# A change to a kernel

A Trainium2 kernel in Tile. Each change is traced through the code before it is run; then its result is given, and at the end why.

## The inputs

From the reference program:

~~~python
kernel_name = 'mk_macaron_d2_jaxref_r8_f7df9a'
~~~

The reference program's inputs, by name, type and shape:

~~~text
L0_attn_x: float32 [2, 1024, 256]
L0_attn_ln1_g: float32 [256]
L0_attn_ln1_b: float32 [256]
L0_attn_ln2_g: float32 [256]
L0_attn_ln2_b: float32 [256]
L0_attn_tm_decay: float32 [256]
L0_attn_tm_first: float32 [256]
L0_attn_tm_mk: float32 [1, 1, 256]
L0_attn_tm_mv: float32 [1, 1, 256]
L0_attn_tm_mr: float32 [1, 1, 256]
L0_attn_Wk: float32 [256, 256]
L0_attn_Wv: float32 [256, 256]
L0_attn_Wr: float32 [256, 256]
L0_attn_Wo: float32 [256, 256]
L0_attn_cm_mk: float32 [1, 1, 256]
L0_attn_cm_mr: float32 [1, 1, 256]
L0_attn_Wkey: float32 [1024, 256]
L0_attn_Wval: float32 [256, 1024]
L0_attn_Wcr: float32 [256, 256]
L0_ffn_gate_w: float32 [256, 8]
L0_ffn_w_gate: float32 [8, 256, 176]
L0_ffn_w_up: float32 [8, 256, 176]
L0_ffn_w_down: float32 [8, 176, 256]
L0_ffn_sw_gate: float32 [256, 352]
L0_ffn_sw_up: float32 [256, 352]
L0_ffn_sw_down: float32 [352, 256]
L1_attn_W_in: float32 [768, 256]
L1_attn_b_in: float32 [768]
L1_attn_W_out: float32 [256, 256]
L1_attn_b_out: float32 [256]
L1_ffn_gate_w: float32 [256, 32]
L1_ffn_wg: float32 [32, 256, 96]
L1_ffn_wu: float32 [32, 256, 96]
L1_ffn_wd: float32 [32, 96, 256]
L1_ffn_sg: float32 [256, 192]
L1_ffn_su: float32 [256, 192]
L1_ffn_sd: float32 [192, 256]
~~~

## The kernel

This version passes the check below. Parts that the changes do not touch are left out, as marked.

~~~python
from contextlib import ExitStack, contextmanager
import concourse.bass as bass
import concourse.tile as tile
from concourse import mybir
from concourse._compat import with_exitstack
from concourse.masks import make_identity, make_upper_triangular
F32 = mybir.dt.float32
I32 = mybir.dt.int32
AF = mybir.ActivationFunctionType
ALU = mybir.AluOpType
AX = mybir.AxisListType
P = 128
D = 256
DC = D // P
BATCH, SEQ = 2, 1024
NTOK = BATCH * SEQ
NT = NTOK // P
BT = 4
TB = BT * P
NB = NTOK // TB
TPB = SEQ // P
EPS = 1e-5
ROT = D // 2
FF = 4 * D
MOE = {
# ... lines 26 to 28 left out
def moe_blocks(m, tiles=NT):
    return (tiles * P * m["K"] + m["E"] * (P - 1)) // P
SURE = {"L0": moe_blocks(MOE["L0"]), "L1": 68}
ENGINES = (
# ... lines 33 to 38 left out
def macaron_kernel(ctx: ExitStack, tc: tile.TileContext, a: dict, out: bass.AP):
    nc = tc.nc
    ctx.enter_context(tc.block(schedule_with_timeline_sim=True))
    const = ctx.enter_context(tc.tile_pool(name="const", bufs=1))
    xpool = ctx.enter_context(tc.tile_pool(name="x", bufs=1))
    work = ctx.enter_context(tc.tile_pool(name="work", bufs=2))
    small = ctx.enter_context(tc.tile_pool(name="small", bufs=2))
    back = ctx.enter_context(tc.tile_pool(name="back", bufs=2))
    psum = ctx.enter_context(
        tc.tile_pool(name="psum", bufs=2, space=bass.MemoryType.PSUM)
    )
    def bank(tag, name):
        return psum.tile([P, TB], F32, tag=tag, name=name)
    ident = const.tile([P, P], F32, name="ident")
    make_identity(nc, ident)
    eps = const.tile([P, 1], F32, name="eps")
    nc.gpsimd.memset(eps, EPS)
    ones = const.tile([P, 1], F32, name="ones")
    nc.gpsimd.memset(ones, 1.0)
    SYNC = mybir.DependencyInfo(mybir.DependencyClass.Sync, mybir.DependencyReason.DATA)
    row128 = const.tile([P, P], F32, name="row128")
    with tc.tile_pool(name="numbers", bufs=1) as pool:
        numbers = pool.tile([P, P], I32, name="numbers")
# ... lines 62 to 64 left out
    before = const.tile([P, P], F32, name="before")
    make_upper_triangular(nc, before, 1.0, diag=False)
    every = const.tile([P, P], F32, name="every")
    nc.gpsimd.memset(every, 1.0)
    before128 = const.tile([P, 32], F32, name="before128")
    nc.vector.tensor_scalar(before128, before[:, 0:32], float(P), None, ALU.mult)
    upto128 = const.tile([P, 32], F32, name="upto128")
# ... lines 72 to 74 left out
    behind128 = const.tile([P, 32], F32, name="behind128")
    nc.vector.tensor_scalar(behind128, upto128, -1.0, float(P), ALU.mult, ALU.add)
    own128 = const.tile([P, 32], F32, name="own128")
    nc.vector.tensor_scalar(own128, ident[:, 0:32], float(P), None, ALU.mult)
    others128 = const.tile([P, 32], F32, name="others128")
    nc.vector.tensor_scalar(others128, own128, -1.0, float(P), ALU.mult, ALU.add)
    x = []
    for t in range(NT):
        xt = xpool.tile([P, D], F32, name=f"x{t}")
        x.append(xt)
    def load_x(b):
        for t in range(BT * b, BT * b + BT):
            nc.sync.dma_start(out=x[t], in_=a["x"][t * P : (t + 1) * P, :])
    def load_square(pool, name):
        rows, cols = a[name].shape
        w = pool.tile([P, rows // P, cols], F32, name=f"w_{name}")
        nc.sync.dma_start(out=w, in_=a[name].rearrange("(c p) o -> p c o", p=P))
        return w
    def statistics(src, n, name):
        mv = small.tile([P, n, 2], F32, tag="mv", name=f"mv_{name}", bufs=4)
        for i in range(n):
            st = small.tile([P, 6], F32, tag="st", name=f"st_{name}_{i}", bufs=4)
            nc.vector.bn_stats(st, src[i])
            nc.vector.bn_aggr(mv[:, i, :], st)
        rstd = small.tile([P, n], F32, tag="rstd", name=f"rstd_{name}", bufs=4)
        nc.scalar.activation(rstd, mv[:, :, 1], AF.Sqrt, bias=eps)
        nc.vector.reciprocal(rstd, rstd)
        shift = small.tile([P, n], F32, tag="shift", name=f"shift_{name}", bufs=4)
        nc.vector.scalar_tensor_tensor(shift, mv[:, :, 0], -1.0, rstd, ALU.mult, ALU.mult)
        return rstd, shift
    def normalize(src, dst, n, name):
        rstd, shift = statistics(src, n, name)
        for i in range(n):
            if i % 2:
                nc.scalar.activation(
                    dst[i], src[i], AF.Identity, bias=shift[:, i : i + 1], scale=rstd[:, i : i + 1]
                )
            else:
                nc.vector.tensor_scalar(
                    dst[i], src[i], rstd[:, i : i + 1], shift[:, i : i + 1], ALU.mult, ALU.add
                )
        return rstd, shift
    def transposed(src, c, name):
        pt = bank("pt", f"pt_{name}_{c}")
        for i in range(BT):
            nc.tensor.transpose(
                pt[:, i * P : (i + 1) * P], src[i][:, c * P : (c + 1) * P], ident
            )
        return pt
    def quad(pool, tag, name, bufs=None):
        t = pool.tile([P, BT, D], F32, tag=tag, name=name, bufs=bufs)
        return [t[:, i, :] for i in range(BT)]
    def route(w, lg, name, taken=None, comb=None):
        E, K = w["E"], w["K"]
        S = E + 8 - K
        s = small.tile([P, BT, S], F32, tag="s", name=f"s_{name}")
        nc.vector.memset(s, -1.0)
        sc = s[:, :, 0:E]
        if K == 2:
            mx = small.tile([P, BT], F32, tag="mx", name=f"mx_{name}")
# ... lines 135 to 139 left out
            tot = small.tile([P, BT], F32, tag="tot", name=f"tot_{name}")
# ... lines 141 to 144 left out
            )
        else:
            nc.scalar.activation(sc, lg, AF.Sigmoid)
        m8 = small.tile([P, BT, 8], F32, tag="m8", name=f"m8_{name}")
# ... lines 149 to 151 left out
        rest = small.tile([P, BT, S], F32, tag="rest", name=f"rest_{name}")
        for i in range(BT):
            nc.vector.match_replace(rest[:, i, :], m8[:, i, :], s[:, i, :], -2.0)
        if taken is None:
            taken = small.tile([P, BT, E], F32, tag="taken", name=f"taken_{name}")
        nc.vector.tensor_scalar(taken, rest[:, :, 0:E], -1.5, None, ALU.is_lt)
        if comb is None:
            comb = small.tile([P, BT, E], F32, tag="comb", name=f"comb_{name}")
# ... lines 160 to 162 left out
        else:
            tot = small.tile([P, BT], F32, tag="tot", name=f"tot_{name}")
# ... lines 165 to 171 left out
    def sparse_tiles(pool, layer):
        m = MOE[layer]
        E, H = m["E"], m["H"]
        C = -(-H // P)
        HP = H // C
        SH = 2 * H
        SU = -(-4 * H // TB)
        SC = -(-SH // P)
        rows = [(r, min(P, SH - r)) for r in range(0, SH, P)] if SH % P > 64 else [
            (k * (SH // SC), SH // SC) for k in range(SC)
        ]
        return dict(
            m,
            C=C,
            HP=HP,
            SH=SH,
            SU=SU,
            rows=rows,
            gu=pool.tile([P, DC, E, 2, H], F32, name=f"{layer}gu"),
            sgu=pool.tile([P, DC, SU, 2, SH // SU], F32, name=f"{layer}sgu"),
            sdown=pool.tile([P, SC, D], F32, name=f"{layer}sdown"),
            router=pool.tile([P, DC, E], F32, name=f"{layer}router"),
        )
    def load_sparse(w, layer, down_pool, pieces, after_first=None):
# ... lines 196 to 198 left out
        SH, SU, H, E = w["SH"], w["SU"], w["H"], w["E"]
        if down_pool is not None:
            w["down"] = down_pool.tile([w["HP"], E, w["C"], D], F32, name=f"{layer}down")
# ... lines 202 to 209 left out
        for k, (r, m) in enumerate(w["rows"]):
            nc.sync.dma_start(
                out=w["sdown"][0:m, k, :], in_=a[f"{layer}_down"][r : r + m, :]
            )
        if after_first is not None:
            after_first()
        step = E // pieces
        for lo in range(0, E, step):
            cols = slice(SH + lo * H, SH + (lo + step) * H)
            for z, k in enumerate(("gate", "up")):
                for c in range(DC):
# ... lines 221 to 225 left out
                    )
            if down_pool is not None:
                load_down(w, layer, lo, step)
    def load_down(w, layer, lo, n):
        cols = slice(w["SH"] + lo * w["H"], w["SH"] + (lo + n) * w["H"])
        nc.sync.dma_start(
            out=w["down"][:, lo : lo + n, :, :],
            in_=a[f"{layer}_down"][cols, :].rearrange(
                "(e c p) d -> p e c d", c=w["C"], p=w["HP"]
            ),
        )
    def fill_slots(xs, n, behind=None):
        zero = const.tile([P, D], F32, tag="zero", name=f"zero_{n}")
        nc.gpsimd.memset(zero, 0.0)
        d = nc.sync.dma_start(
            out=xs.rearrange("(n p) d -> p n d", p=P),
            in_=zero.unsqueeze(1).to_broadcast([P, n, D]),
        )
        if behind is not None:
            tc.add_manual_dep(d.ins, behind.name, SYNC, reason="not beside the blocks' loads")
    BLOCK = {"L0": 2.45, "L1": 1.41}
    SHARED = {"L0": 4.0, "L1": 4.8}
    CALL = 1.27
    still = const.tile([P, 96], F32, name="still")
    class Clock:
        now = pool = 0.0
        last = None
        block = {}
        threads = []
        calls = 0
        def called(self, d):
            self.last = d.ins
            self.pool = max(self.pool, self.now) + CALL
            self.calls += 1
            if self.calls % 3 == 0:
                for _ in range(5):
                    with tc.issue_after(self.last):
                        self.last = nc.gpsimd.memset(still, 0.0).ins
        def call(self, rank):
            yield self.pool + 0.01 * rank
            while self.pool > self.now:
                yield self.pool + 0.01 * rank
        def forget(self):
            self.last = None
            self.block.clear()
        def did(self, **kinds):
            for k, d in kinds.items():
                self.block[k] = d.ins
        def run(self, us):
            self.end = self.now + us
            while True:
                t = min(self.threads, default=None, key=lambda t: (t[0], t[1]))
                if t is None or t[0] > self.end:
                    break
                self.now = max(self.now, t[0])
                try:
                    t[0] = next(t[2])
                except StopIteration:
                    self.threads.remove(t)
            self.now = self.end
        def spent(self, us, gap):
            self.end += us
            return self.now + gap
        def begin(self, rank, thread):
            self.threads.append([self.now, rank, thread])
    clock = Clock()
    @contextmanager
    def in_turn():
        if clock.last is None:
            yield
        else:
            with tc.issue_after(clock.last):
                yield
    @contextmanager
    def behind_blocks():
        with ExitStack() as st:
            for d in clock.block.values():
                st.enter_context(tc.issue_after(d))
            yield
    HT = NT // 2
    QK = 3
    WHO = 4
    XB = 5
    def sparse_moe(layer, w, name, x, xs, ys, moe, given=None, out=None, bufs=2):
        E, K, H, C, HP = (w[k] for k in ("E", "K", "H", "C", "HP"))
        SH, SU, rows = w["SH"], w["SU"], w["rows"]
        NT = len(x)
        NB = NT // BT
        NBLK, sure = moe_blocks(w, NT), SURE[layer]
        first = [moe_blocks(w, BT * (g + 1)) for g in range(NB)]
        taken = moe.tile([P, NT, E], F32, tag="taken", name=f"taken_{name}", bufs=bufs)
        comb = moe.tile([P, NT, E], F32, tag="comb", name=f"comb_{name}", bufs=bufs)
        slot = moe.tile([P, NT, E], F32, tag="slot", name=f"slot_{name}", bufs=bufs)
        top = back.tile([P, NT, 8], F32, tag="top", name=f"top_{name}", bufs=2)
        idx = back.tile([P, NT, K], I32, tag="idx", name=f"idx_{name}", bufs=3)
        wk = back.tile([P, NT, K], F32, tag="wk", name=f"wk_{name}", bufs=2)
        who = moe.tile([1, P], I32, tag="who", name=f"who_{name}", bufs=bufs)
        used = moe.tile([1, 1], I32, tag="used", name=f"used_{name}", bufs=bufs)
        xn, xT = {}, {}
        if given is not None:
            xn[0], xT[0] = given
        scattered, stored, groups = [], [], []
        home = {"pool": moe}
        def places(t):
            h, i = divmod(t, HT)
            if h not in xn:
                pool = home["pool"]
                xn[h] = pool.tile([P, HT, D], F32, tag="xn", name=f"xn_{name}_{h}", bufs=2)
                xT[h] = pool.tile([P, DC, SEQ], F32, tag="xT", name=f"xTs_{name}_{h}", bufs=2)
            return xn[h], xT[h], i
        sent = {}
        def features_of(b, xb, xbT, o, sub):
            normalize(x[BT * b : BT * b + BT], xb, BT, sub)
            for c in range(DC):
                nc.scalar.copy(xbT[:, c, o * P : o * P + TB], transposed(xb, c, sub))
# ... lines 341 to 358 left out
        def plan(g):
# ... lines 360 to 366 left out
            count = small.tile([E, 1], F32, tag="count", name=f"count_{sub}", bufs=2)
            if g == 0:
                nc.vector.tensor_copy(count, pc[0:E, 0:1])
            else:
                nc.vector.tensor_tensor(count, pc[0:E, 0:1], groups[-1]["count"], ALU.add)
            over = small.tile([E, hi], F32, tag="over", name=f"over_{sub}")
            nc.vector.tensor_scalar(over, steps128[0:E, 0:hi], count, None, ALU.is_lt)
            cum = small.tile([E, 1], F32, tag="cum", name=f"cum_{sub}", bufs=5)
            nc.vector.tensor_reduce(cum, over, AX.X, ALU.add)
            own = cum
            if g > 0:
                own = small.tile([E, 1], F32, tag="own", name=f"own_{sub}", bufs=2)
                nc.vector.tensor_tensor(own, cum, groups[-1]["cum"], ALU.subtract)
            pr = bank("py", f"rank_{sub}")[:, 0 : BT * E].rearrange("p (t e) -> p t e", e=E)
            nc.tensor.matmul(pr, before, taken[:, lo:hi, :], start=True, stop=False)
            for t in range(BT - 1):
                nc.tensor.matmul(
                    pr[:, t + 1 : BT, :],
                    every,
                    taken[:, lo + t : lo + t + 1, :].to_broadcast([P, BT - 1 - t, E]),
                    start=False,
                    stop=False,
                )
            more, by = (own, before128) if g == 0 else (groups[-1]["count"], ident)
            nc.tensor.matmul(
                pr,
                more.to_broadcast([E, P]),
                by[0:E, 0:E].unsqueeze(1).to_broadcast([E, BT, E]),
                start=False,
                stop=True,
            )
            pb = bank("pt", f"far_{sub}")
            sums = [((own, before128),)]
            if g > 0:
                past = groups[-1]["cum"]
                sums = [((past, others128), (own, before128)), ((past, own128),), ((own, ident),)]
            for z, terms in enumerate(sums):
                for k, (v, m) in enumerate(terms):
                    nc.tensor.matmul(
# ... lines 406 to 408 left out
                        start=(k == 0),
                        stop=(k == len(terms) - 1),
                    )
            far = small.tile([P, 3, E], F32, tag="far", name=f"far_{sub}", bufs=2)
            n = len(sums)
            nc.vector.tensor_copy(
                far[:, 0:n, :], pb[:, 0 : n * E].rearrange("p (z e) -> p z e", e=E)
            )
            sl, tk = slot[:, lo:hi, :], taken[:, lo:hi, :]
            if g == 0:
                open_ = far[:, 0, :]
                nc.vector.scalar_tensor_tensor(sl, pr, 1.0, tk, ALU.add, ALU.mult)
            else:
                def wide(v):
                    return v.unsqueeze(1).to_broadcast([P, BT, E])
                was = groups[-1]["open"]
                step = small.tile([P, 2, E], F32, tag="step", name=f"step_{sub}", bufs=2)
                nc.vector.tensor_tensor(step[:, 0, :], far[:, 0, :], was, ALU.subtract)
# ... lines 427 to 430 left out
                nc.vector.tensor_tensor(sl, sl, tk, ALU.mult)
                open_ = step[:, 1, :]
                if g < NB - 1:
                    nc.vector.scalar_tensor_tensor(
                        open_, far[:, 2, :], 0.5, step[:, 0, :], ALU.is_gt, ALU.mult
                    )
                    nc.vector.tensor_tensor(open_, open_, was, ALU.add)
            for t in range(lo, hi):
                nc.vector.max(top[:, t, :], slot[:, t, :])
            nc.vector.tensor_scalar(idx[:, lo:hi, :], top[:, lo:hi, 0:K], -1.0, None, ALU.add)
            groups.append(dict(count=count, cum=cum, open=open_))
        def scatter(g, rank=0):
            for t in range(BT * g, BT * g + BT):
                for k in range(K):
                    yield from clock.call(rank)
                    with in_turn():
                        d = nc.gpsimd.indirect_dma_start(
                            out=xs,
                            out_offset=bass.IndirectOffsetOnAxis(
# ... lines 450 to 455 left out
                    tc.declare_no_dep(
                        d.ins, group=f"slots_{name}", reason="a slot is one pair's"
                    )
                    tc.add_to_no_dep_group(f"slots_{name}", d.ins)
                    scattered.append(d.ins)
        def owners():
            pc = bank("pt", f"ends_{name}")
            for g in range(NB):
                terms = [(upto128, groups[g]["cum"])]
                if g > 0:
                    terms.append((behind128, groups[g - 1]["cum"]))
                for k, (m, v) in enumerate(terms):
                    nc.tensor.matmul(
# ... lines 469 to 478 left out
            ends = small.tile([E, NB], F32, tag="ends", name=f"ends_{name}")
            nc.vector.tensor_copy(ends, pc[0:E, 0:NB])
            passed = small.tile([E, NB, P], F32, tag="passed", name=f"passed_{name}", bufs=1)
# ... lines 482 to 490 left out
            whole = small.tile([1, P], F32, tag="whole", name=f"whole_{name}", bufs=1)
# ... lines 492 to 498 left out
        def weights(h):
            ts = slice(HT * h, HT * h + HT)
            for k in range(K):
                same = moe.tile(
                    [P, HT, E], F32, tag="same", name=f"same_{name}_{h}_{k}", bufs=1
                )
                nc.vector.tensor_tensor(
                    same,
                    slot[:, ts, :],
                    top[:, ts, k : k + 1].to_broadcast([P, HT, E]),
                    ALU.is_equal,
                )
# ... lines 511 to 513 left out
        def part_of(t):
            parts[t] += 1
            if out is not None and parts[t] == 2:
                nc.sync.dma_start(out=out[t * P : (t + 1) * P, :], in_=x[t])
        def gates(dst, pg, width, sub):
            g = work.tile([P, width], F32, tag="g", name=f"g_{sub}", bufs=4)
            nc.scalar.activation(g, pg[:, 0:width], AF.Silu)
            nc.vector.tensor_tensor(dst, g, pg[:, width : 2 * width], ALU.mult)
        def shared_hidden(t):
            h = work.tile([P, SH], F32, tag="h", name=f"h_{name}_{t}")
            _, xbT, i = places(t)
            W = SH // SU
            for u in range(SU):
                pg = bank("pa" if u % 2 == 0 else "pb", f"pg_{name}_{t}_{u}")[:, 0 : 2 * W]
                for c in range(DC):
                    nc.tensor.matmul(
# ... lines 530 to 537 left out
        def turn(h, pieces, sub):
            pt = bank("pt", f"ph_{sub}")
            n = len(pieces)
            hT = work.tile([P, n, P], F32, tag="hT", name=f"hT_{sub}", bufs=3)
            for k, (r, m) in enumerate(pieces):
                nc.tensor.transpose(pt[0:m, k * P : (k + 1) * P], h[:, r : r + m], ident)
            lo = 0
            while lo < n:
                hi = lo
                while hi < n and pieces[hi][1] == pieces[lo][1]:
                    hi += 1
                m = pieces[lo][1]
# ... lines 550 to 553 left out
            return hT
        def shared(t0, t1):
            hs, hTs = {}, {}
            for q in range(t0, t1 + 2):
                if q < t1:
                    hs[q] = shared_hidden(q)
                if t0 <= q - 1 < t1:
                    hTs[q - 1] = turn(hs.pop(q - 1), rows, f"{name}_{q - 1}")
                if q >= t0 + 2:
                    t = q - 2
                    hT = hTs.pop(t)
                    py = bank("py", f"py_{name}_{t}")[:, 0:D]
                    for k, (r, m) in enumerate(rows):
                        nc.tensor.matmul(
# ... lines 568 to 570 left out
                            start=(k == 0),
                            stop=(k == len(rows) - 1),
                        )
                    nc.vector.scalar_tensor_tensor(x[t], py, 0.5, x[t], ALU.mult, ALU.add)
# ... lines 575 to 578 left out
        def fetch(b):
            xb = home["pool"].tile([P, D], F32, tag="xb", name=f"xb_{name}_{b}", bufs=XB)
            d = nc.sync.dma_start(out=xb, in_=xs[b * P : (b + 1) * P, :])
            for s in scattered:
                tc.add_manual_dep(d.ins, s.name, SYNC, reason="all tokens are at their slots")
            xbs[b] = xb
        def features(b):
            xb = xbs.pop(b)
            px = bank("pb", f"px_{name}_{b}")
            for c in range(DC):
                nc.tensor.transpose(
                    px[:, c * P : (c + 1) * P], xb[:, c * P : (c + 1) * P], ident
                )
            xbT = home["pool"].tile([P, DC, P], F32, tag="xbT", name=f"xbT_{name}_{b}", bufs=2)
            nc.scalar.copy(xbT.rearrange("p c t -> p (c t)"), px[:, 0 : DC * P])
            xbTs[b] = xbT
        def look_up(b):
            n = min(WHO, (sure if b < sure else NBLK) - b)
            regs = [nc.tensor.alloc_register(f"who_{name}_{b + i}") for i in range(n)]
            nc.tensor.load(regs, who[0:1, b : b + n])
            for i in range(n):
                ws[b + i] = nc.tensor.snap(regs[i], donate=True, min_val=0, max_val=E - 1)
        def inner(b):
            if b in (0, sure):
                look_up(b)
            xbT = xbTs.pop(b)
            e = ws[b]
            pg = bank("pa", f"pg_{name}_b{b}")[:, 0 : 2 * H]
            for c in range(DC):
# ... lines 608 to 613 left out
                )
            if (b + 1) % WHO == 0 and b + 1 < NBLK and b + 1 != sure:
                look_up(b + 1)
            h = work.tile([P, SH], F32, tag="h", name=f"h_{name}_b{b}")[:, 0:H]
            gates(h, pg, H, f"{name}_b{b}")
            bh[b] = h
        def outward(b):
            hT, e = bhT.pop(b), ws.pop(b)
            py = bank("py", f"py_{name}_b{b}")[:, 0:D]
            for k in range(C):
# ... lines 624 to 630 left out
            yb = home["pool"].tile([P, D], F32, tag="yb", name=f"yb_{name}_{b}", bufs=3)
            clock.did(vector=nc.vector.tensor_copy(yb, py), tensor=mm)
            d = nc.sync.dma_start(out=ys[b * P : (b + 1) * P, :], in_=yb)
            stored.append(d.ins)
        gathered, latest, ready = {}, {}, set()
        def gather(t, k):
            yk = back.tile([P, D], F32, tag="yk", name=f"yk_{name}_{t}_{k}", bufs=8)
            n = first[t // BT]
            with in_turn():
                d = nc.gpsimd.indirect_dma_start(
                    out=yk,
                    out_offset=None,
                    in_=ys[0 : n * P, :],
                    in_offset=bass.IndirectOffsetOnAxis(ap=idx[:, t, k : k + 1], axis=0),
                )
            clock.called(d)
            for s in stored[0:n]:
                tc.add_manual_dep(d.ins, s.name, SYNC, reason="the blocks are done")
            gathered[t, k] = yk
        def add_back(t, k):
            added = nc.vector.scalar_tensor_tensor(
                x[t], gathered.pop((t, k)), wk[:, t, k : k + 1], x[t], ALU.mult, ALU.add
            )
            latest["add"] = added.ins
            if k == K - 1:
                part_of(t)
        def combine(g, rank=0, lag=4):
            pairs = [(t, k) for t in range(BT * g, BT * g + BT) for k in range(K)]
            for n in range(len(pairs) + lag):
                if n < len(pairs):
                    yield from clock.call(rank)
                    gather(*pairs[n])
                else:
                    yield clock.now + 0.8
                if n >= lag:
                    with behind_blocks():
                        add_back(*pairs[n - lag])
        def some(b0, b1):
            for q in range(b0, b1 + 4):
                if q < b1:
                    fetch(q)
                if b0 <= q - 1 < b1:
                    features(q - 1)
                if b0 <= q - 2 < b1:
                    inner(q - 2)
                if b0 <= q - 3 < b1:
                    bhT[q - 3] = turn(bh.pop(q - 3), pieces, f"{name}_b{q - 3}")
                if q >= b0 + 4:
                    outward(q - 4)
                yield
        def blocks():
            g = 0
            for n, _ in enumerate(some(0, sure)):
                if g < NB and n == first[g] + 3:
                    ready.add(g)
                    g += 1
                yield BLOCK[layer]
            if sure < NBLK:
# ... lines 689 to 694 left out
                )
                with tc.If(n > sure):
                    for _ in some(sure, NBLK):
                        pass
# ... lines 699 to 701 left out
        return dict(
# ... lines 703 to 707 left out
            weights=weights,
            shared=shared,
            blocks=blocks,
            combine=combine,
            latest=latest,
            ready=ready,
            groups=NB,
        )
    rw = {}
    def load_rwkv(pool):
        for v in ("ln1_g", "ln1_b", "ln2_g", "ln2_b", "tm_first", "tm_mk", "tm_mv", "tm_mr", "cm_mk", "cm_mr"):
            t = pool.tile([P, DC], F32, name=f"v_{v}")
            with nc.allow_non_contiguous_dma(reason="256 numbers, once"):
                nc.sync.dma_start(out=t, in_=a[v].rearrange("(c p) -> p c", p=P))
            rw[v] = t
            if "_m" in v:
                u = pool.tile([P, DC], F32, name=f"u_{v}")
                nc.vector.tensor_scalar(u, t, -1.0, 1.0, ALU.mult, ALU.add)
                rw[f"1-{v}"] = u
        for m in ("WkT", "WvT", "WrT", "WoT", "WcrT", "WkeyT", "WvalT"):
            rw[m] = load_square(pool, m)
    def shifted(src, g, bias, tag, b, before, name):
        n = quad(rw["in"], "xn", f"n_{name}", bufs=1)
        normalize(src, n, BT, name)
        hT = rw["in" if tag == "h1T" else "pool"].tile(
            [P, DC, TB + 1], F32, tag=tag, name=f"hT_{name}", bufs=2
        )
        if before is None:
            nc.vector.memset(hT[:, :, 0:1], 0.0)
        else:
            nc.vector.tensor_copy(hT[:, :, 0:1], before[:, :, TB : TB + 1])
        for c in range(DC):
# ... lines 740 to 747 left out
    def mixed(hT, v, tag, name):
        o = rw["in" if tag == "mk" else "pool"].tile(
            [P, DC, TB], F32, tag=tag, name=f"{tag}_{name}", bufs=1
        )
        for c in range(DC):
            t = rw["in"].tile([P, TB], F32, tag="mixt", name=f"mixt_{tag}_{name}_{c}", bufs=2)
            nc.scalar.activation(t, hT[:, c, 0:TB], AF.Copy, scale=rw[f"1-{v}"][:, c : c + 1])
            nc.vector.scalar_tensor_tensor(
                o[:, c, :], hT[:, c, 1 : TB + 1], rw[v][:, c : c + 1], t, ALU.mult, ALU.add
            )
        return o
    def across(ps, w, oc, src):
        for c in range(DC):
            nc.tensor.matmul(
                ps,
                w[:, c, oc * P : (oc + 1) * P],
                src[:, c, :],
                start=(c == 0),
                stop=(c == DC - 1),
            )
    def down(ps, src, i, w):
        n = w.shape[1]
        for c in range(n):
            nc.tensor.matmul(
                ps,
                src[:, c, i * P : (i + 1) * P],
                w[:, c, :],
                start=(c == 0),
                stop=(c == n - 1),
            )
    held = {}
    def time_mix_job(b):
        name = f"tm_{b}"
        xb = x[BT * b : BT * b + BT]
        def prep():
            xl = quad(rw["in"], "xl", f"xl_{name}", bufs=3)
            normalize(xb, xl, BT, f"{name}_a")
            before = held[("h", b - 1)] if b * TB % SEQ else None
            held["h", b] = shifted(xl, rw["ln1_g"], rw["ln1_b"], "h1T", b, before, name)
            held["xl", b] = xl
        def main():
# ... lines 789 to 792 left out
            rv = pool.tile([P, DC, TB], F32, tag="rv", name=f"rv_{name}", bufs=1)
            for oc in range(DC):
# ... lines 795 to 800 left out
                ww = pool.tile([P, TB], F32, tag="ww", name=f"ww_{name}_{oc}", bufs=1)
                nc.scalar.activation(ww, pk, AF.Identity, bias=rw["tm_first"][:, oc : oc + 1])
                dp = pool.tile([P, TB], F32, tag="dp", name=f"dp_{name}_{oc}", bufs=1)
                nc.vector.scalar_tensor_tensor(dp, ww, -1e38, ww, ALU.max, ALU.subtract)
                e2 = pool.tile([P, TB], F32, tag="e2", name=f"e2_{name}_{oc}", bufs=1)
                nc.scalar.activation(e2, dp, AF.Exp, scale=-1.0)
                av = pool.tile([P, TB], F32, tag="av", name=f"av_{name}_{oc}", bufs=1)
# ... lines 808 to 810 left out
                sr = pool.tile([P, TB], F32, tag="sr", name=f"sr_{name}_{oc}", bufs=1)
# ... lines 812 to 820 left out
    def channel_mix_job(b):
        name = f"cm_{b}"
        xb = x[BT * b : BT * b + BT]
        def prep():
            before = held[("h2", b - 1)] if b * TB % SEQ else None
            held["h2", b] = shifted(
                held["xl", b], rw["ln2_g"], rw["ln2_b"], "h2T", b, before, name
            )
            for i in range(BT):
                nc.gpsimd.tensor_tensor(xb[i], xb[i], held["xl", b][i], ALU.add)
        def main():
            pool = rw["pool"]
# ... lines 833 to 836 left out
            sk = pool.tile([P, FF // P, TB], F32, tag="sk", name=f"sk_{name}", bufs=1)
# ... lines 838 to 842 left out
            for i in range(BT):
                pr = bank("pb", f"pcr_{name}_{i}")[:, 0:D]
                down(pr, cr, i, rw["WcrT"])
                sr = pool.tile([P, D], F32, tag="csr", name=f"csr_{name}_{i}", bufs=2)
# ... lines 847 to 853 left out
    at = {}
    def load_attention(pool):
        at["WinT"] = load_square(pool, "WinT")
        at["WoutT"] = load_square(pool, "WoutT")
        for k, n in (("b_in", 3 * D), ("b_out", D)):
            at[k] = pool.tile([P, n], F32, name=f"bc_{k}")
            nc.sync.dma_start(out=at[k], in_=a[k].partition_broadcast(P))
        at["turns"] = pool.tile([P, 2, TPB, ROT // 2], F32, name="at_turns")
    def load_turns(moe):
        for t in range(TPB):
            both = moe.tile([P, 2, ROT], F32, tag="turn", name=f"turn_table_{t}", bufs=2)
            for k, table in enumerate(("cos", "sin")):
                nc.sync.dma_start(out=both[:, k, :], in_=a[table][t * P : (t + 1) * P, :])
            nc.vector.tensor_copy(
                at["turns"][:, :, t, :],
                both.rearrange("p k (n two) -> p k n two", two=2)[:, :, :, 1],
            )
    def wait(done):
        while not done():
            yield clock.now + 1.0
    def attend(s, moe, added, result):
        name = f"at_{s}"
        xs = x[TPB * s : TPB * s + TPB]
        xl = moe.tile([P, TPB, D], F32, tag="xn", name=f"axl_{name}", bufs=2)
        xT = moe.tile([P, DC, SEQ], F32, tag="xT", name=f"axT_{name}", bufs=2)
        ss = small.tile([P, TPB], F32, tag="ss", name=f"ss_{name}")
        minus = {}
        def norms(g):
# ... lines 882 to 888 left out
            more = small.tile([P, BT], F32, tag="more", name=f"more_{name}_{g}")
# ... lines 890 to 894 left out
        def tile_of(t):
# ... lines 896 to 906 left out
            qk = moe.tile([P, 2, D], F32, tag="qk", name=f"qk_{name}_{t}", bufs=QK)
# ... lines 908 to 912 left out
            turn = moe.tile([P, 2, ROT], F32, tag="turn", name=f"turn_{name}_{t}", bufs=2)
            pairs = qk.rearrange("p q (n two) -> p q n two", two=2)[:, :, 0 : ROT // 2, :]
            turned = turn.rearrange("p q (n two) -> p q n two", two=2)
            sines = at["turns"][:, 1, t, :].unsqueeze(1).to_broadcast([P, 2, ROT // 2])
            nc.vector.scalar_tensor_tensor(
                turned[:, :, :, 0], pairs[:, :, :, 1], -1.0, sines, ALU.mult, ALU.mult
            )
            nc.vector.tensor_tensor(turned[:, :, :, 1], pairs[:, :, :, 0], sines, ALU.mult)
            nc.vector.tensor_tensor(
                pairs,
                pairs,
                at["turns"][:, 0, t, :].unsqueeze(1).unsqueeze(3).to_broadcast([P, 2, ROT // 2, 2]),
                ALU.mult,
# ... lines 926 to 944 left out
        for g in range(TPB // BT):
            yield from wait(lambda: g in added)
            with behind_blocks():
                norms(g)
            yield clock.now + 8.0
            for t in range(g * BT, (g + 1) * BT):
                with behind_blocks():
                    tile_of(t)
                yield clock.spent(2.6, 4.6)
# ... lines 954 to 956 left out
        wA = moe.tile([P, DC, D], F32, tag="qk", name=f"wA_{name}", bufs=QK)
        pA = bank("pt", f"pA_{name}")
        A = small.tile([P, DC], F32, tag="A", name=f"A_{name}")
# ... lines 960 to 974 left out
        def out_of(t):
            po = bank("py", f"po_{name}_{t}")[:, 0:D]
            down(po, xT, t, wA)
            g, i = divmod(t, BT)
            nc.vector.scalar_tensor_tensor(
                xs[t], po, minus[g][:, i : i + 1], xs[t], ALU.add, ALU.add
            )
        result.update(out_of=out_of, given=(xl, xT))
    def run(jobs, begun):
        for j, (_, main) in enumerate(jobs):
            nxt = jobs[j + 1][0] if j + 1 < len(jobs) and j + 1 >= begun else None
            for n, _ in enumerate(main()):
                if nxt is not None and n == 1:
                    nxt()
                    nxt = None
            if nxt is not None:
                nxt()
    xs, ys = {}, {}
    for k, layer, tiles in (("L0", "L0", NT), ("A", "L1", HT), ("B", "L1", HT)):
        n = moe_blocks(MOE[layer], tiles)
        xs[k] = tc.dram_tile([n * P, D], F32, name=f"xs_{k}")
        ys[k] = tc.dram_tile([n * P, D], F32, name=f"ys_{k}")
    load_x(0)
    l0_stack = ExitStack()
    l0_pool = l0_stack.enter_context(tc.tile_pool(name="l0", bufs=1, side="right"))
    w0 = sparse_tiles(l0_pool, "L0")
    def rest_of_x():
        for b in range(1, NB):
            load_x(b)
        fill_slots(xs["L0"], moe_blocks(MOE["L0"]))
    load_sparse(w0, "L0", l0_pool, 4, after_first=rest_of_x)
    rwkv = [time_mix_job(0)]
    def slots_of(b):
        def slots():
            m0["prep"](b)
            m0["plan"](b)
            every_step(m0["scatter"](b))
        return slots
    for b in range(1, NB):
        rwkv += [time_mix_job(b), channel_mix_job(b - 1)]
    rwkv.append(channel_mix_job(NB - 1))
    def all_of(part):
        for us in part:
            clock.run(us)
    def every_step(part):
        clock.pool = 0.0
        for _ in part:
            clock.pool = 0.0
    def given_rows(m, groups, added, rank=0):
        for g in groups:
            yield from wait(lambda: g in m["ready"])
            yield clock.now + 3.0
            yield from m["combine"](g, rank)
            added.add(g)
    def begin(m):
        for g in range(m["groups"]):
            m["prep"](g)
            m["plan"](g)
            every_step(m["scatter"](g))
        m["owners"]()
    fill = []
    def settle(*done):
        while not all(d() for d in done):
            clock.run(next(fill[0], 0.0) if fill else 1.0)
            while fill and fill[0].gi_frame is None:
                fill.pop(0)
    def filled():
        while fill:
            all_of(fill.pop(0))
    with ExitStack() as rwkv_stack:
        weights = rwkv_stack.enter_context(tc.tile_pool(name="rwkvw", bufs=1))
        rw["in"] = rwkv_stack.enter_context(tc.tile_pool(name="rwkv_in", bufs=1))
        begun = 2
        with tc.tile_pool(name="moe_L0_0", bufs=1) as pool:
            m = sparse_moe("L0", w0, "L0_0", x, xs["L0"], ys["L0"], pool, bufs=1)
            begin(m)
            load_rwkv(weights)
            for h in range(2):
                m["weights"](h)
            every_step(m["shared"](0, HT))
            added = set()
            def first_jobs():
                for b in range(begun):
                    yield from wait(lambda: b in added)
                    rwkv[b][0]()
            clock.begin(0, given_rows(m, range(NB), added))
            clock.begin(1, first_jobs())
            all_of(m["blocks"]())
            all_of(m["shared"](HT, NT))
            settle(lambda: NB - 1 in added)
        for h in range(2):
            fill_slots(xs["AB"[h]], moe_blocks(MOE["L1"], HT), behind=m["latest"]["add"])
            fill_slots(
                ys["AB"[h]][SURE["L1"] * P :, :],
                moe_blocks(MOE["L1"], HT) - SURE["L1"],
                behind=m["latest"]["add"],
            )
        clock.forget()
        rw["pool"] = rwkv_stack.enter_context(tc.tile_pool(name="rwkv", bufs=1))
        early_pool = l0_stack.enter_context(tc.tile_pool(name="early", bufs=1, side="right"))
# ... lines 1075 to 1083 left out
        )
        run(rwkv, begun)
    moe_pool = ctx.enter_context(tc.tile_pool(name="moe", bufs=1))
    l1_pool = ctx.enter_context(tc.tile_pool(name="l1", bufs=1))
    w1 = sparse_tiles(l1_pool, "L1")
    load_sparse(w1, "L1", None, 4)
    m0["home"]["pool"] = moe_pool
    for b in range(NB):
        slots_of(b)()
    m0["owners"]()
    every_step(m0["shared"](0, HT))
    for h in range(2):
        m0["weights"](h)
    m1, m2 = {}, {}
    summed0 = {0}
    added0, summed, ready1, ready2 = set(), {0}, [set(), set()], [set(), set()]
    sent1, sent2 = [set(), set()], [set(), set()]
    def half(n, h, **more):
        k = "AB"[h]
        return sparse_moe(
            "L1", w1, f"L1_{n}{k}", x[HT * h : HT * h + HT], xs[k], ys[k], moe_pool, **more
        )
    def onward(m, g, planned):
        with behind_blocks():
            m["prep"](g)
        yield clock.spent(3.0, 12.0)
        with behind_blocks():
            m["plan"](g)
        yield clock.spent(2.0, 7.0)
        planned.add(g)
    def first_pass(h):
        for g in range(2):
            yield from wait(lambda: 2 * h + g in added0)
            if g == 0:
                yield from wait(lambda: h in summed0)
                m1[h] = half(0, h)
            yield from onward(m1[h], g, ready1[h])
        with behind_blocks():
            m1[h]["owners"]()
            m1[h]["weights"](0)
        yield clock.now
    def second_pass(h):
        added, result = set(), {}
        clock.begin(1, given_rows(m1[h], range(2), added, 2 * h + 1))
        yield from wait(lambda: h in summed)
        yield from attend(h, moe_pool, added, result)
        m2[h] = half(
            1,
            h,
            given=result["given"],
            out=out[HT * h * P : (HT * h + HT) * P, :],
        )
        for g in range(2):
            with behind_blocks():
                for t in range(BT * g, BT * g + BT):
                    result["out_of"](t)
            yield clock.spent(3.6, 6.0)
            yield from onward(m2[h], g, ready2[h])
        with behind_blocks():
            m2[h]["owners"]()
            m2[h]["weights"](0)
        yield clock.now
    def sends(m, planned, sent, h, rank):
        for g in range(2):
            yield from wait(lambda: g in planned[h])
            yield from m[h]["scatter"](g, rank)
            sent[h].add(g)
    def between():
        yield from given_rows(m0, (0, 1), added0)
        yield from wait(lambda: 0 in ready1[0])
        yield from m1[0]["scatter"](0)
        yield from given_rows(m0, (2,), added0)
        yield from wait(lambda: 1 in ready1[0])
        yield from m1[0]["scatter"](1)
        sent1[0].add(1)
        yield from given_rows(m0, (3,), added0)
        for g in range(2):
            yield from wait(lambda: g in ready1[1])
            yield from m1[1]["scatter"](g)
        sent1[1].add(1)
    clock.begin(0, between())
    for h in range(2):
        clock.begin(1 + h, first_pass(h))
    all_of(m0["blocks"]())
    all_of(m0["shared"](HT, NT))
    summed0.add(1)
    settle(lambda: 1 in ready1[0])
    l0_stack.close()
    at_pool = ctx.enter_context(tc.tile_pool(name="attention", bufs=1, side="right"))
    w1["down"] = at_pool.tile([w1["HP"], w1["E"], w1["C"], D], F32, name="L1down")
    for lo in range(0, w1["E"], 8):
        load_down(w1, "L1", lo, 8)
    load_attention(at_pool)
    load_turns(moe_pool)
    fill.append(m1[0]["shared"](0, HT))
    settle(lambda: 1 in sent1[0])
    filled()
    clock.begin(1, second_pass(0))
    clock.begin(0, sends(m2, ready2, sent2, 0, 0))
    all_of(m1[0]["blocks"]())
    settle(lambda: 1 in sent1[1])
    fill.append(m1[1]["shared"](0, HT))
    clock.begin(3, second_pass(1))
    clock.begin(2, sends(m2, ready2, sent2, 1, 2))
    all_of(m1[1]["blocks"]())
    settle(lambda: 1 in ready2[0])
    filled()
    summed.add(1)
    fill.append(m2[0]["shared"](0, HT))
    settle(lambda: 1 in sent2[0])
    done = [set(), set()]
    clock.begin(4, given_rows(m2[0], range(2), done[0], 4))
    all_of(m2[0]["blocks"]())
    settle(lambda: 1 in ready2[1])
    filled()
    all_of(m2[1]["shared"](0, 2))
    settle(lambda: 1 in sent2[1])
    clock.begin(5, given_rows(m2[1], range(2), done[1], 5))
    all_of(m2[1]["blocks"]())
    all_of(m2[1]["shared"](2, HT))
    settle(lambda: 1 in done[0], lambda: 1 in done[1])
def kernel(**inputs):
    import numpy as np
    import concourse.bacc as bacc
    from concourse.bass_utils import run_bass_kernel_spmd
    i = {k: np.asarray(v) for k, v in inputs.items()}
    f32 = np.float32
    def experts(w):
        return w.transpose(1, 0, 2).reshape(w.shape[1], -1)
    arrays = {"x": i["L0_attn_x"].reshape(NTOK, D)}
    for layer, src, (g, u, d, sg, su, sd) in (
        ("L0", "L0_ffn_", ("w_gate", "w_up", "w_down", "sw_gate", "sw_up", "sw_down")),
        ("L1", "L1_ffn_", ("wg", "wu", "wd", "sg", "su", "sd")),
    ):
        w = {k: i[src + k] for k in (g, u, d, sg, su, sd)}
        arrays[f"{layer}_router"] = i[src + "gate_w"]
        arrays[f"{layer}_gate"] = np.concatenate([w[sg], experts(w[g])], axis=1)
        arrays[f"{layer}_up"] = np.concatenate([w[su], experts(w[u])], axis=1)
        arrays[f"{layer}_down"] = np.concatenate([w[sd], w[d].reshape(-1, D)], axis=0)
    for k in ("ln1_g", "ln1_b", "ln2_g", "ln2_b", "tm_first", "tm_mk", "tm_mv", "tm_mr", "cm_mk", "cm_mr"):
        arrays[k] = i[f"L0_attn_{k}"].reshape(D)
    for k in ("Wk", "Wv", "Wr", "Wo", "Wcr", "Wkey", "Wval"):
        arrays[f"{k}T"] = i[f"L0_attn_{k}"].T
    arrays["WinT"] = i["L1_attn_W_in"].T
    arrays["WoutT"] = i["L1_attn_W_out"].T
    arrays["b_in"] = i["L1_attn_b_in"]
    arrays["b_out"] = i["L1_attn_b_out"]
    inv = f32(1) / (10000.0 ** (np.arange(0, ROT, 2) / ROT)).astype(f32)
    ang = np.repeat(np.arange(SEQ, dtype=f32)[:, None] * inv[None, :], 2, axis=-1)
    sign = np.tile(np.array([-1.0, 1.0], f32), ROT // 2)
    arrays["cos"] = np.cos(ang).astype(f32)
    arrays["sin"] = (np.sin(ang) * sign).astype(f32)
    nc = bacc.Bacc("TRN2", target_bir_lowering=False, num_devices=1)
    sent, aps = {}, {}
    for k, v in arrays.items():
        v = np.ascontiguousarray(v)
        sent[f"in_{k}"] = v
        aps[k] = nc.dram_tensor(
            f"in_{k}", v.shape, mybir.dt.from_np(v.dtype), kind="ExternalInput"
        ).ap()
    out = nc.dram_tensor("out", (NTOK, D), F32, kind="ExternalOutput").ap()
    with tile.TileContext(nc) as tc:
        macaron_kernel(tc, aps, out)
    r = run_bass_kernel_spmd(nc, [sent], core_ids=[0])
    return r.results[0]["out"].reshape(BATCH, SEQ, D)
~~~

## The check

Each version is built for the chip and then run in the instruction-level simulator with its race detector on. The run must end, and the outputs must be finite and agree with the reference within bounds. A version can fail by a data race, a semaphore race, a deadlock, NaN or inf, wrong values, a read of memory that it has not written, or a refusal by the build. The simulator fills memory that was never written with NaN and refuses most reads of bytes that still belong to an earlier tile. Tile gives a tile its slot at its first write; tiles of one tag take their slots in the order in which the code first writes them, while other ready work may be reordered; a deadlock over slots is found when the kernel is built.

## Change 1, to the kernel above

~~~diff
--- before.py
+++ after.py
@@ -246,27 +246,42 @@
     BLOCK = {"L0": 2.45, "L1": 1.41}
     SHARED = {"L0": 4.0, "L1": 4.8}
     CALL = 1.27
+    PAUSE = 1.4
     still = const.tile([P, 96], F32, name="still")
+    pauses = {"on": True}
     class Clock:
         now = pool = 0.0
-        last = None
         block = {}
         threads = []
-        calls = 0
+        row = []
+        still = None
         def called(self, d):
-            self.last = d.ins
+            self.row.append(d.ins)
             self.pool = max(self.pool, self.now) + CALL
-            self.calls += 1
-            if self.calls % 3 == 0:
-                for _ in range(5):
-                    with tc.issue_after(self.last):
-                        self.last = nc.gpsimd.memset(still, 0.0).ins
+            if len(self.row) == 3:
+                if pauses["on"]:
+                    self.pause()
+                else:
+                    self.row.clear()
+                    self.still = d.ins
+        def pause(self):
+            with ExitStack() as st:
+                for ins in self.row:
+                    st.enter_context(tc.issue_after(ins))
+                d = nc.gpsimd.memset(still, 0.0)
+            for _ in range(4):
+                with tc.issue_after(d.ins):
+                    d = nc.gpsimd.memset(still, 0.0)
+            self.row.clear()
+            self.still = d.ins
+            self.pool += PAUSE
         def call(self, rank):
             yield self.pool + 0.01 * rank
             while self.pool > self.now:
                 yield self.pool + 0.01 * rank
         def forget(self):
-            self.last = None
+            self.row.clear()
+            self.still = None
             self.block.clear()
         def did(self, **kinds):
             for k, d in kinds.items():
@@ -291,11 +306,12 @@
     clock = Clock()
     @contextmanager
     def in_turn():
-        if clock.last is None:
+        with ExitStack() as st:
+            for ins in [clock.still] if clock.still is not None else []:
+                st.enter_context(tc.issue_after(ins))
+            for ins in clock.row:
+                st.enter_context(tc.issue_after(ins))
             yield
-        else:
-            with tc.issue_after(clock.last):
-                yield
     @contextmanager
     def behind_blocks():
         with ExitStack() as st:
@@ -655,16 +671,24 @@
             if k == K - 1:
                 part_of(t)
         def combine(g, rank=0, lag=4):
-            pairs = [(t, k) for t in range(BT * g, BT * g + BT) for k in range(K)]
-            for n in range(len(pairs) + lag):
-                if n < len(pairs):
-                    yield from clock.call(rank)
-                    gather(*pairs[n])
-                else:
-                    yield clock.now + 0.8
-                if n >= lag:
+            open_ = []
+            def add(n):
+                while len(open_) > n:
                     with behind_blocks():
-                        add_back(*pairs[n - lag])
+                        add_back(*open_.pop(0))
+            for t in range(BT * g, BT * g + BT):
+                for k in range(K):
+                    since = clock.now
+                    for due in clock.call(rank):
+                        yield due
+                        if clock.now - since > 3 * CALL + PAUSE:
+                            add(0)
+                    gather(t, k)
+                    open_.append((t, k))
+                    add(lag)
+            for n in range(lag):
+                yield clock.now + 0.8
+                add(lag - 1 - n)
         def some(b0, b1):
             for q in range(b0, b1 + 4):
                 if q < b1:
@@ -1035,9 +1059,12 @@
     fill = []
     def settle(*done):
         while not all(d() for d in done):
-            clock.run(next(fill[0], 0.0) if fill else 1.0)
-            while fill and fill[0].gi_frame is None:
-                fill.pop(0)
+            if fill:
+                all_of(fill.pop(0))
+            else:
+                clock.run(1.0)
+    def shared_of(m):
+        fill.extend(m["shared"](t, t + 2) for t in range(0, HT, 2))
     def filled():
         while fill:
             all_of(fill.pop(0))
@@ -1094,7 +1121,7 @@
     every_step(m0["shared"](0, HT))
     for h in range(2):
         m0["weights"](h)
-    m1, m2 = {}, {}
+    m1, m2, planning = {}, {}, []
     summed0 = {0}
     added0, summed, ready1, ready2 = set(), {0}, [set(), set()], [set(), set()]
     sent1, sent2 = [set(), set()], [set(), set()]
@@ -1107,10 +1134,15 @@
         with behind_blocks():
             m["prep"](g)
         yield clock.spent(3.0, 12.0)
+        if g == 0:
+            yield from wait(lambda: not planning)
+            planning.append(m)
         with behind_blocks():
             m["plan"](g)
         yield clock.spent(2.0, 7.0)
         planned.add(g)
+        if g == m["groups"] - 1:
+            planning.pop()
     def first_pass(h):
         for g in range(2):
             yield from wait(lambda: 2 * h + g in added0)
@@ -1175,21 +1207,21 @@
         load_down(w1, "L1", lo, 8)
     load_attention(at_pool)
     load_turns(moe_pool)
-    fill.append(m1[0]["shared"](0, HT))
+    shared_of(m1[0])
     settle(lambda: 1 in sent1[0])
     filled()
     clock.begin(1, second_pass(0))
     clock.begin(0, sends(m2, ready2, sent2, 0, 0))
     all_of(m1[0]["blocks"]())
     settle(lambda: 1 in sent1[1])
-    fill.append(m1[1]["shared"](0, HT))
+    shared_of(m1[1])
     clock.begin(3, second_pass(1))
     clock.begin(2, sends(m2, ready2, sent2, 1, 2))
     all_of(m1[1]["blocks"]())
     settle(lambda: 1 in ready2[0])
     filled()
     summed.add(1)
-    fill.append(m2[0]["shared"](0, HT))
+    shared_of(m2[0])
     settle(lambda: 1 in sent2[0])
     done = [set(), set()]
     clock.begin(4, given_rows(m2[0], range(2), done[0], 4))
@@ -1200,6 +1232,7 @@
     settle(lambda: 1 in sent2[1])
     clock.begin(5, given_rows(m2[1], range(2), done[1], 5))
     all_of(m2[1]["blocks"]())
+    pauses["on"] = False
     all_of(m2[1]["shared"](2, HT))
     settle(lambda: 1 in done[0], lambda: 1 in done[1])
 def kernel(**inputs):
~~~

### Trace

1. The hunks, in the diff's order.
- `Clock`: `last` and `calls` give way to `row` and `still`. The five GpSimd memsets of the const tile `still` [128, 96] move into `pause()`, which also adds `PAUSE = 1.4` to `pool`.
- `in_turn`: issue-order edges to `clock.still` and to every instruction in `row`, in place of `clock.last`.
- `combine`: rewritten around a list `open_`. It touches tag `yk` (`bufs=8`, pool `back`), `x[t]`, `wk`, `idx` and `ys`.
- `settle`: runs a whole `fill` item per trip. `shared_of` cuts `shared(0, HT)` into four calls of two tiles.
- `planning`: a trace-time list used as a lock in `onward`. It concerns tags `count`, `own`, `far`, `step` (`bufs=2`) and `cum` (`bufs=5`).
- Three `fill.append` lines become `shared_of`. They touch PSUM tags `pa`, `pt`, `py` and the work tags `h`, `hT`, `g`.
- `pauses["on"] = False` after the last `blocks()`.

2. Are the names and operands sound? `still = None` in the class body is a class attribute, and a method does not see class scope for a bare name. So `nc.gpsimd.memset(still, 0.0)` in `pause` reaches the enclosing SBUF tile, which is legal for GpSimd. `row` is mutated in place and is reset at length 3 in both branches. `tc.issue_after` receives `.ins` values, nested through an `ExitStack` as in `behind_blocks`. Every edge points at an instruction traced earlier, so these edges form no cycle. Calls 1, 2, 3, the five memsets and call 4 keep the same order on the GpSimd queue as before. No printed line reads `still`.

3. `shared_of` builds a generator expression, and `fill.extend` consumes it at once, so `t` takes 0, 2, 4, 6. For `shared(0, 2)`, `q` runs 0..3: hidden at 0 and 1, turn at `q` = 1 and 2, output at `q` = 2 and 3. For `shared(6, 8)` the outputs are tiles 6 and 7. All eight tiles are covered once. At most two `h` tiles (`work`, `bufs=2`) and two `hT` tiles (`bufs=3`) are live. The tail of `shared` (lines 575 to 578) is left out.

4. Is every fill item still run? Old `settle` advanced `fill[0]` a step at a time, and other threads were traced in the middle of the pipeline. Now `all_of(fill.pop(0))` runs an item to its end, with threads traced at its yields only.
- `m1[0]`: `filled()` drains the list before `second_pass(0)` begins, and `summed` starts as `{0}`.
- `m1[1]`: drained by `filled()` before `summed.add(1)`, which `second_pass(1)` waits on before `attend`.
- `m2[0]`: what remains after `settle(lambda: 1 in sent2[0])` is drained by the `filled()` after `m2[0]["blocks"]()`.

`shared` reads `xT` from `places(t)`, which `prep` writes. `shared_of(m1[0])` follows `settle(lambda: 1 in ready1[0])`. `shared_of(m1[1])` follows `1 in sent1[1]`. `shared_of(m2[0])` follows `1 in ready2[0]`. Both preps are traced before each of these.

5. Does `combine` add every pair once? With K = 2, BT = 4 there are 8 pairs. After gathers 1 to 4, `add(4)` does nothing. After gather 5 it adds (t0, 0), and after gather 8 it has added four. The tail calls `add(3)`, `add(2)`, `add(1)`, `add(0)`. An early `add(0)` empties the list from the front, and the later calls then add less. The order within a tile stays k = 0 to K-1, so `part_of(t)` fires after the last add. Each `add_back` pops a key that `gather` stored earlier. The output DMA needs `parts[t] == 2`, so the shared part and the routed part may arrive in either order. The sums onto `x[t]` can change order, which moves fp32 rounding only.

6. Can tag `yk` run out of its 8 slots? A thread holds at most 4 across a yield and 5 just after a gather. That is the same bound as the old `n >= lag` rule, and `add(0)` only lowers it. With two threads, A holds 4, and B holds 4 and gathers a 5th, which makes nine tiles traced before B's add. The ninth waits for a slot. In first-write order the ninth gather needs any one release. B's oldest add reads a tile gathered earlier and does not depend on the ninth gather. Its extra edges from `behind_blocks()` point at earlier block instructions, which do not read `yk`. The slot therefore frees. Three threads at once would need `m1[0]`, `m1[1]` and `m2[0]` to combine together. `m2[0]` exists only after `attend(0)` has seen `g in added` for both groups, so `m1[0]` is finished by then. `m2[1]` likewise follows `m1[1]`. A possible trio is `m1[1]`, `m2[0]` and `m2[1]`, and this last ordering excludes it.

7. Can the `planning` lock stall the trace or unbalance? For an L1 half, `NT = len(x)` = 8 and `groups` = 2, so the push is at g = 0 and the pop at g = 1. `wait` tests `done()` before yielding, and `planning.append(m)` follows with no yield between, so one holder exists at a time.
- `first_pass(0)` holding the lock needs `1 in added0`, which `between` gives first.
- `first_pass(1)` needs `2 in added0`, which `between` gives after `0 in ready1[0]`. So pass 0 has locked first. Pass 0 finishes without pass 1, `1 in ready1[0]` arrives, and group 3 follows.
- A `second_pass` holder runs g = 0 and g = 1 with timed yields only.
- `second_pass(0)` may wait on `first_pass(1)`, which depends on `between` alone.

No cycle forms, and every `settle` condition is reached.

8. What does the lock do to the two-slot tags? `plan(1)` reads `groups[-1]["count"]` and writes a new `count`, so one module needs both slots. A second module's `count` written in between could block it. The lock keeps each module's two plans adjacent, which removes that case. `cum` has 5 slots and lives until `owners()`. Two halves hold 4, and `owners()` is traced in the same step as the pop.

9. Does retiming break the manual DRAM edges? `fetch` takes an edge from each entry of `scattered`, and each `blocks()` still follows a `settle` on `sent1` or `sent2`. `gather` takes edges from `stored[0:n]`, and `given_rows` still waits on `g in m["ready"]`, which is set at `n == first[g] + 3` with `outward(q - 4)` one step behind. The `yield clock.now + 3.0` exceeds both `BLOCK` values (2.45, 1.41), so that store is traced first. `PAUSE` only delays gathers further. The end of `blocks`, behind the `tc.If` part, is left out.

10. Are `wk` and shared slots safe under the new interleaving? `weights(0)` is traced 7.0 after `plan(1)`, in the same step that adds 1 to `ready`, and combines come after `blocks()`. Tags `xn` and `xT` (`bufs=2`) are shared with `attend`, whose allocation waits on `h in summed`, and that gate is unchanged. `tile_of` and `norms` are partly left out, so their slot use is not counted here.

11. The last hunk drops memsets from the final stretch. Toward the calls they carried issue-order edges only, and the `else` branch keeps the chain through `self.still = d.ins`. No data wait of another instruction goes with them.

12. Weighing. No printed line gives a certain fault. The residual risk is a slot deadlock at build, because the trace order of threads shifts across tags `yk`, `xn`, `xT` and the PSUM tags. The riskiest new access is the `plan` of a second half while another is open, and `yield from wait(lambda: not planning)` closes it. For `yk`, `add(lag)` and `add(0)` bound the count. The forecast is a pass, with deadlock at build as the next most likely result.

Verdict before the run: it passes the check (chance of passing: 66 in 100).

### Result

The version passed the check.

## Why change 1 passed

A near version deadlocked:

~~~text
DeadlockException: Deadlock detected!
Tile h_L1_1A_b68_14458 (needed by I-14437, BassTileConditionalBlock from kernel.py::720) is waiting for a slot of tag 'h' of pool 'work' (bufs=2); only 1 of that tag's slots is held (by h_L1_1A_4_12042), but this control-flow block can't start until as many are free as its body uses.
If the tiles on a line above must be live at the same time, raise bufs= for their tag or give some of them another tag.
  line 1275, in kernel: with tile.TileContext(nc) as tc:
~~~

From that version to this one:

~~~diff
--- before.py
+++ after.py
@@ -1060,7 +1060,10 @@
     def settle(*done):
         while not all(d() for d in done):
-            clock.run(next(fill[0], 0.0) if fill else 1.0)
-            while fill and fill[0].gi_frame is None:
-                fill.pop(0)
+            if fill:
+                all_of(fill.pop(0))
+            else:
+                clock.run(1.0)
+    def shared_of(m):
+        fill.extend(m["shared"](t, t + 2) for t in range(0, HT, 2))
     def filled():
         while fill:
@@ -1205,5 +1208,5 @@
     load_attention(at_pool)
     load_turns(moe_pool)
-    fill.append(m1[0]["shared"](0, HT))
+    shared_of(m1[0])
     settle(lambda: 1 in sent1[0])
     filled()
@@ -1212,5 +1215,5 @@
     all_of(m1[0]["blocks"]())
     settle(lambda: 1 in sent1[1])
-    fill.append(m1[1]["shared"](0, HT))
+    shared_of(m1[1])
     clock.begin(3, second_pass(1))
     clock.begin(2, sends(m2, ready2, sent2, 1, 2))
@@ -1219,5 +1222,5 @@
     filled()
     summed.add(1)
-    fill.append(m2[0]["shared"](0, HT))
+    shared_of(m2[0])
     settle(lambda: 1 in sent2[0])
     done = [set(), set()]
~~~

The weak place is between `settle(lambda: 1 in sent2[0])` and `all_of(m2[0]["blocks"]())`, where no `filled()` stands. `blocks()` ends in `tc.If(n > sure)`, and `inner` inside it takes tiles of tag `h` (pool `work`, `bufs=2`), the tag that `shared_hidden` also uses.

The near version advanced `shared(0, HT)` with `next(fill[0], 0.0)` and could stop mid-pipeline. The message names the pair. `h_L1_1A_4` is `shared_hidden(4)` of `m2[0]`. Its `turn` would be traced only after the blocks, by `settle(lambda: 1 in ready2[1])` or the `filled()` that follows it. `h_L1_1A_b68` is the first conditional block, since `SURE["L1"]` is 68. The rule comes from the message: the block "can't start until as many are free as its body uses". One held slot stops it, and that slot is released only after the block.

Here `all_of(fill.pop(0))` runs an item to its end. `shared_of` makes each item two tiles, both turned before it returns, and an unstarted generator holds no tile. No `h` from `shared` is live at the `tc.If`.

The original kernel has the old `settle` too. No printed line protects it there. It passes the check, so its clock timing likely left no `h` open at that point (inferred, since the state there is not printed).

On a chip. No chip run of this version is shown, and a pass in the simulator leaves that open.

The trace in hindsight. Steps 3 and 4 held the deciding facts (items run whole; `m2[0]` has no `filled()` before its blocks), but neither tied tag `h` to `tc.If`. Step 12 ranked the `planning` lock as riskiest and left `h` off its list of tags.

Step 9 is false in "one step behind ... so that store is traced first". At `n == first[g] + 3`, `outward(first[g] - 1)` is already traced, so `stored[0:n]` of `gather` is complete without the 3.0 delay.

Its "each `blocks()`" holds for the L1 halves only, since the L0 scatters are run by `every_step`.

Step 10 is false in "combines come after `blocks()`": `ready.add(g)` is inside `blocks()`, and `given_rows` is begun before it, so combines are traced while it runs. Its point about `wk` stands for the L1 halves, since their `blocks()` follow a `settle` on `sent1` or `sent2`, and `scatter` of group 1 waits on the set that is filled in the same step as `weights(0)`.

Step 5's K = 2 is a guess, because `MOE` is left out, and it is false for the L1 halves. `by[0:E, 0:E]` on `before128` [128, 32] needs E of at most 32, and a block 68 needs `moe_blocks` of at least 69 for 8 tiles, so K is at least 5 there. The bound of four open pairs comes from `lag` and does not change. Steps 3, 9 and 10 rested on left-out lines. The pass settles the slot doubts over `yk`, `xn` and `xT` for this build.

To carry over. When a change retimes trace-time generators that can be left part-way, list the pool tags each one holds at its yields. Check that each of them that is used in the body of a `tc.If` traced before the generator resumes leaves as many slots free as that body uses.
